# A change to a kernel

A Trainium2 kernel in raw Bass. Each change is traced through the code before it is run; then its result is given, and at the end why.

## The inputs

From the reference program:

~~~python
kernel_name = 'mk_vit_tower_postln_d2_tok_img1024_r4_68bce4'
~~~

The reference program's inputs, by name, type and shape:

~~~text
x: float32 [16, 3, 96, 96]
L0_tok_W: float32 [768, 256]
L0_tok_b: float32 [256]
L0_attn_Wq: float32 [256, 256]
L0_attn_Wk: float32 [256, 256]
L0_attn_Wv: float32 [256, 256]
L0_attn_Wo: float32 [256, 256]
L0_attn_bo: float32 [256]
L0_attn_rel_emb: float32 [32, 16]
L0_ffn_gate_w: bfloat16 [32, 256]
L0_ffn_bias: float32 [32]
L0_ffn_W1: bfloat16 [32, 256, 128]
L0_ffn_W3: bfloat16 [32, 256, 128]
L0_ffn_W2: bfloat16 [32, 128, 256]
L0_ffn_sw1: bfloat16 [128, 256]
L0_ffn_sw3: bfloat16 [128, 256]
L0_ffn_sw2: bfloat16 [256, 128]
L1_attn_w_qkv: float32 [768, 256]
L1_attn_w_out: float32 [256, 256]
L1_attn_b_out: float32 [256]
L1_ffn_phi_w: float32 [2048, 256]
L1_ffn_phi_b: float32 [2048]
L1_ffn_expert_w: float32 [64, 256, 256]
L1_ffn_expert_b: float32 [64, 256]
~~~

## The kernel

This version passes the check below. Parts that the changes do not touch are left out, as marked.

~~~python
from contextlib import ExitStack
import concourse.bass as bass
from concourse import mybir
ALU = mybir.AluOpType
ACT = mybir.ActivationFunctionType
AX = mybir.AxisListType
F32 = mybir.dt.float32
F16 = mybir.dt.float16
BF16 = mybir.dt.bfloat16
U32 = mybir.dt.uint32
P = 128
NIMG, SEQ = 16, 36
TOK = NIMG * SEQ
D = 256
KD = D // P
TILES = -(-TOK // P)
TPAD = TILES * P
LAST = TOK - (TILES - 1) * P
HEADS, DH = 16, 16
HH = HEADS // KD
GROUP = NIMG // 2
GT = GROUP * SEQ
SLOT = 64
# ... lines 24 to 27 left out
SE, SP = 64, 32
NP_ = SE * SP
NPT = NP_ // P
HALF = NP_ // 2
EPS = 1e-5
# ... lines 33 to 48 left out
CF_W = _at
# ... lines 50 to 53 left out
CB_W = _at + _at % 2
class Chain:
# ... lines 56 to 63 left out
    def link(self, ins):
        self.need(self.mark(ins))
def build(nc, a, out):
    ctx = ExitStack()
    with ctx:
# ... lines 69 to 72 left out
        bank = [ctx.enter_context(nc.psum_tensor(f"bank{i}", [P, 512], F32)) for i in range(8)]
        cf = sb("cf", [P, CF_W])
        cb = sb("cb", [P, CB_W], BF16)
# ... lines 76 to 87 left out
        hT = sb("hT", [P, KD, TPAD])
        xhi = sb("xhi", [P, KD, TPAD], F16)
        xlo = sb("xlo", [P, KD, TPAD], F16)
        stats = sb("stats", [P, 8, 6])
        mv = sb("mv", [P, 8, 2])
        ln = sb("ln", [P, 5, 8])
# ... lines 94 to 100 left out
        def carve(at, *shape):
            n = 1
            for s in shape:
                n *= s
            v = r1[:, at:at + n]
            assert at + n <= R1, (at, shape)
            if len(shape) > 1:
                names = "abcdef"[:len(shape)]
                v = v.rearrange("p (" + " ".join(names) + ") -> p " + " ".join(names),
                                **{x: s for x, s in zip(names[1:], shape[1:])})
            return v
        patches = carve(0, PATCH_K, TOK)
        tokw = carve(PATCH_K * TOK, PATCH_K, D)
        BD = carve(0, 4, GROUP, HH, SEQ)
        at = 4 * GROUP * HH * SEQ
        Vbd = carve(at, NIMG, HEADS // 2, 32); at += NIMG * HEADS // 2 * 32
        xTi = carve(at, KD, NIMG, SLOT); at += KD * NIMG * SLOT
        pads = carve(at, 2, KD, NIMG, SLOT); at += 2 * KD * NIMG * SLOT
# ... lines 119 to 126 left out
        at = low
        Qs = carve(at, 2, 4, GT); at += 8 * GT
        rt = carve(at, 2, 2, GT)
        E1 = carve(at, 3, 2, 2, 4, SEQ); at += 12 * 4 * SEQ
        dn1 = xhi[:, 0, 0:8 * SEQ].bitcast(F32).rearrange("p (a b) -> p a b", a=2)
        at = 0
# ... lines 133 to 147 left out
        at = 0
        L = carve(at, TILES, NP_); at += TILES * NP_
        phib = carve(at, NP_); at += NP_
        ebr = carve(at, 2, D); at += 2 * D
        Eb = carve(at, 4, HALF)
        CT = carve(at, 2, NPT, P); at += 2 * NPT * P
# ... lines 154 to 160 stand in the diff
        AGAIN = EW_SLOTS + AW_SLOTS + PHI_SLOTS
        def expert_at(e, n=1):
# ... lines 163 to 171 left out
        def s(name):
            if name not in S:
                S[name] = sem(name)
            return S[name]
# ... lines 176 to 183 left out
        for n in ("hT_mm hT_sb h_tr h_res xTi_ok zero_ok bias_mm bias_ok relp_ok "
                  "q_mm q_sb k_mm kbd_ok kbd_act v_mm v_sb_a v_sb_d sc_mm sc_free mx_ok sub_ok exp_ok rs_ok p_ok "
# ... lines 186 to 193 stand in the diff
        def tiles(t):
            return P if t < TILES - 1 else LAST
        def rows(b, t):
            return bank[b + t // 2][:, (t % 2) * D:(t % 2 + 1) * D]
        def piece(g, dh):
            return dh * 2 + g
        @block.sync
        def _(sp):
# ... lines 202 to 204 left out
            sp.dma_start(cf[:, :], a["cf"]).then_inc(s("ld_const"), 16)
            sp.dma_start(cb[:, :], a["cb"]).then_inc(s("ld_const"), 16)
# ... lines 207 to 217 left out
            for k in range(KD):
# ... lines 219 to 225 stand in the diff
            sp.wait_ge(s("g_st"), 16)
# ... lines 227 to 231 left out
            sp.dma_start(attn_b[:, :], a["bo1"].partition_broadcast(P)).then_inc(s("ld_bo1"), 16)
# ... lines 233 to 240 left out
            def slot_bias(n):
                for j in range(4):
                    sp.dma_start(ebr[32 * j:32 * j + 32, n % 2, :],
                                 a["expert_b"][4 * n + j].partition_broadcast(32)).then_inc(ld_eb[n % 2], 16)
# ... lines 245 to 266 left out
        def _(pe):
            mm = nc.tensor.matmul
            def proj(b, w, g, dh, src=hT):
                for k in range(KD):
# ... lines 271 to 280 stand in the diff
            def out_proj(w, signal):
                for t in range(TILES):
                    for k in range(KD):
                        m = mm(rows(0, t), oT[:, k, t * P:(t + 1) * P], aw[:, w, k, :],
                               start=(k == 0), stop=(k == KD - 1), skip_group_check=True)
                    m.then_inc(s(signal), 1)
            def turn(base):
# ... lines 288 to 294 stand in the diff
                pe.wait_ge(ld_patch[k], 32)
# ... lines 296 to 323 left out
            for dh in range(KD):
                for g in range(2):
# ... lines 326 to 345 stand in the diff
                    for im in range(2):
                        img = 2 * i + im
                        m = mm(bank[2 * (i % 2) + dh][64 * im:64 * im + 64, 0:HH * SEQ], pads[:, 0, dh, img, :],
                               BD[:, piece(img // GROUP, dh), img % GROUP].rearrange("p a b -> p (a b)"),
                               start=True, stop=True, skip_group_check=True)
# ... lines 351 to 356 stand in the diff
                    m = nc.tensor.transpose(bank[4 + hp // 4][:, (hp % 4) * P:(hp % 4 + 1) * P],
                                            Pb[:, i % 2, hp].rearrange("p a b -> p (a b)"), ident)
                m.then_inc(s("tr_mm"), 1)
            def apply0(i):
# ... lines 361 to 363 left out
                for im in range(2):
                    for hp in range(HEADS // 2):
                        m = mm(bank[6 + i % 2][32 * (hp % 4):32 * (hp % 4) + 32,
                                              (hp // 4) * 2 * SEQ + im * SEQ:(hp // 4) * 2 * SEQ + (im + 1) * SEQ],
                               Vbd[:, 2 * i + im, hp, :], PT[:, i % 2, hp, im, :],
                               start=True, stop=True, skip_group_check=True)
                m.then_inc(s("av_mm"), 1)
# ... lines 371 to 376 stand in the diff
                    apply0(i - 3)
# ... lines 378 to 381 left out
            pe.wait_ge(s("lnT_sb"), 2)
# ... lines 383 to 432 left out
            for u in range(UNITS + MOE_LAG):
# ... lines 434 to 438 left out
                if u >= MOE_LAG:
# ... lines 440 to 460 stand in the diff
                if st == 0:
                    pe.wait_ge(s("rope_ok"), 8)
                    pe.wait_ge(s("qk_act"), 8)
# ... lines 464 to 470 stand in the diff
                for kind in range(2):
                    bd = BD[:, 2 * (u % 2) + kind]
                    for im in range(2):
# ... lines 474 to 479 left out
                m.then_inc(s("s1_mm"), 1)
            def apply1(st):
                u, j = st // 4, st % 4
                g, dh = u // 2, u % 2
                pe.wait_ge(s("e1m_ok"), st + 1)
                if st >= 2:
                    pe.wait_ge(s("o1_ok"), st - 1)
                for hp in range(4):
                    to = bank[4 + 2 * (st % 2)][32 * hp:32 * hp + 32, :]
# ... lines 489 to 493 left out
                m.then_inc(s("av1_mm"), 1)
            for st in range(18):
                if st < 16:
                    scores1(st)
                if st >= 2:
# ... lines 499 to 505 stand in the diff
            def logits(u):
                hf, t = u // TILES, u % TILES
                for q in range(2):
                    n = 2 * u + q
                    if n >= 4:
                        pe.wait_ge(s("l_sb"), n - 3)
# ... lines 512 to 515 left out
                    m.then_inc(s("l_mm"), 1)
            def gather(u):
                hf, t = u // TILES, u % TILES
                pe.wait_ge(s("nD"), u + 1)
                if u == TILES:
                    pe.wait_ge(s("xt_sb"), 4)
# ... lines 522 to 534 left out
            def slots_out(n):
                pe.wait_ge(s("xtT_sb"), n + 1)
                if n >= 2:
                    pe.wait_ge(s("yt_sb"), n - 1)
                for e in range(4 * n, 4 * n + 4, EW_DMA):
                    i = e // EW_DMA
                    pe.wait_ge(ld_ew[i % len(ld_ew)], 16 * (i // len(ld_ew) + 1))
                for k in range(KD):
                    for j in range(4):
                        e = 4 * n + j
                        m = mm(bank[2 + n % 2][32 * j:32 * j + 32, 0:D], XTt[:, n % 2, k, 32 * j:32 * j + 32],
                               expert_at(e)[:, 0, k, :], start=(k == 0), stop=(k == KD - 1), skip_group_check=True)
                m.then_inc(s("yt_mm"), 1)
# ... lines 548 to 558 left out
            def combine(t):
                pe.wait_ge(s("ct_sb"), 4 * (t + 1))
                if t == 0:
                    pe.wait_ge(s("yt_sb"), NPT)
                    pe.wait_ge(s("xtT_sb"), NPT)
# ... lines 564 to 570 left out
            def slots(n0, n1):
                for n in range(n0, n1 + 1):
                    if n < n1:
                        slots_in(n)
                    if n > n0:
                        slots_out(n - 1)
# ... lines 577 to 586 stand in the diff
                if t < TILES:
                    turn_weights(t)
                combine(t - 1)
# ... lines 590 to 601 stand in the diff
                m.then_inc(s(signal), 1)
            def std(n, width):
                act.wait_ge(s("var_ok"), n)
                A(ln[:, 1, 0:width], ln[:, 0, 0:width], ACT.Sqrt).then_inc(s("std_ok"), 1)
# ... lines 606 to 611 left out
            for i in range(4):
                dh, g = i // 2, i % 2
                act.wait_ge(s("q_mm"), i + 1)
                if i == 0:
# ... lines 616 to 627 stand in the diff
                    act.wait_ge(s("av_mm"), i - 1)
                for b in range(2):
                    m = A(PT[:, i % 2, 4 * b:4 * b + 4],
                          bank[4 + b][:, :].rearrange("p (h i q) -> p h i q", h=4, i=2)[:, :, :, 0:SEQ], ACT.Copy)
                m.then_inc(s("pt_ok"), 1)
            for i in range(PAIRS + 2):
                if i < PAIRS:
                    act.wait_ge(s("sub_ok"), i + 1)
                    A(S0[:, i % 3], S0[:, i % 3], ACT.Exp).then_inc(s("exp_ok"), 1)
                if i >= 2:
                    evac_pt(i - 2)
            std(1, TILES)
# ... lines 640 to 647 stand in the diff
            def unit(u):
# ... lines 649 to 655 left out
            def high(u):
# ... lines 657 to 660 left out
                A(parts[:, u % PARTS, 0, 0:n], act_m[:, u % 3, 0:n], ACT.Copy).then_inc(s("hi_ok"), 1)
            def middle(u):
                act.wait_ge(s("rest_ok"), u + 1)
                n = unit(u)[1]
                A(parts[:, u % PARTS, 1, 0:n], act_r[:, u % 2, 0:n], ACT.Copy).then_inc(s("mid_ok"), 1)
            for u in range(UNITS + 2):
                if u < UNITS:
                    silu(u)
                if u == 1:
                    act.wait_ge(s("gT_mm"), 1)
                    A(gT[0:NEXP, 0:4 * P], bank[7][0:NEXP, :], ACT.Copy).then_inc(s("gT_sb"), 1)
                    A(gT[0:NEXP, 4 * P:TPAD], bank[0][0:NEXP, 0:P], ACT.Copy).then_inc(s("gT_sb"), 1)
                if 1 <= u <= UNITS:
                    high(u - 1)
                if u >= 2:
# ... lines 676 to 699 stand in the diff
                    act.wait_ge(s("av1_mm"), st - 2)
                for kind in range(2):
                    m = A(E1[:, st % 3, kind].rearrange("p a b c -> p (a b c)"),
                          bank[2 * (st % 2) + kind][:, 0:288], ACT.Exp, scale=SCALE)
# ... lines 704 to 713 stand in the diff
            def slots_tanh(n):
                act.wait_ge(s("xln"), n + 1)
                A(Xs[:, n, :], Xs[:, n, :], ACT.Tanh).then_inc(s("xtan"), 1)
            def slots_turned(n):
                act.wait_ge(s("xtT_mm"), n + 1)
                if n >= 2:
# ... lines 720 to 733 stand in the diff
                    if t >= 2 and b == 0:
                        act.wait_ge(s("y_mm"), t - 1)
                    A(CT[:, t % 2, 4 * b:4 * b + 4].rearrange("p a b -> p (a b)"), bank[4 + b][:, :],
                      ACT.Copy).then_inc(s("ct_sb"), 1)
# ... lines 738 to 748 stand in the diff
                weights_turned(t)
            std(4, TILES)
        @block.vector
        def _(dve):
            V = nc.vector
            ch = Chain(dve, s("dve_chain"))
            link = ch.link
            def layernorm(n0, signal, counts, k_last):
                added = []
                for b in range(3):
                    dve.wait_ge(s(signal), counts[b])
# ... lines 760 to 766 left out
                for t in range(TILES):
                    m = V.bn_aggr(mv[:, t, :], stats[:, t, :])
                link(m)
                rstd(n0, TILES, "var_ok", "std_ok")
# ... lines 771 to 776 stand in the diff
                    m = V.bn_stats(stats[:, t, :], h[:, t, :])
# ... lines 778 to 791 stand in the diff
                m.then_inc(s(signal), 1)
            def expand(to, src):
                return V.tensor_tensor(to, src.unsqueeze(2).broadcast_to([P, GROUP, HH, SEQ]),
                                       c["head"].unsqueeze(1).unsqueeze(3).broadcast_to([P, GROUP, HH, SEQ]),
                                       ALU.mult)
            V.memset(hT[:, :, TOK:TPAD], 0.0).then_inc(s("hT_zero"), 1)
# ... lines 798 to 813 left out
            for i in range(3):
                dve.wait_ge(s("h_tr"), i + 1)
                w = 2 if i < 2 else 1
                V.tensor_tensor(h[:, 2 * i:2 * i + w, :],
# ... lines 818 to 830 stand in the diff
                    dve.wait_ge(s("p_ok"), i - 2)
# ... lines 832 to 837 left out
                V.tensor_reduce(sm0[:, i % 3, 0, :], S0[:, i % 3], AX.X, ALU.max).then_inc(s("mx_ok"), 1)
# ... lines 839 to 845 left out
                              bank[6 + i % 2][:, 0:4 * SEQ].rearrange("p (a b) -> p a b", a=KD)).then_inc(s("oT_ok"), 1)
# ... lines 847 to 862 stand in the diff
                                 ALU.add))
# ... lines 864 to 884 left out
            def product(u):
# ... lines 886 to 889 left out
                V.tensor_tensor(act_p[:, u % 2, 0:n], bank[4 + 2 * (u % 2)][:, 0:n], act_s[:, u % 2, 0:n],
                                ALU.mult).then_inc(s("p1_ok"), 1)
            def rest(u):
                n = CHUNKS[u % 2][1]
                dve.wait_ge(s("hi_ok"), u + 1)
                V.tensor_tensor(act_r[:, u % 2, 0:n], act_m[:, u % 3, 0:n], parts[:, u % PARTS, 0, 0:n],
                                ALU.subtract).then_inc(s("rest_ok"), 1)
            def low_part(u):
                n = CHUNKS[u % 2][1]
                dve.wait_ge(s("mid_ok"), u + 1)
                V.tensor_tensor(parts[:, u % PARTS, 2, 0:n], act_r[:, u % 2, 0:n], parts[:, u % PARTS, 1, 0:n],
                                ALU.subtract).then_inc(s("parts_ok"), 1)
            for u in range(UNITS + 2):
# ... lines 903 to 905 left out
                    low_part(u - 2)
# ... lines 907 to 930 stand in the diff
                u, j = st // 4, st % 4
                g, dh = u // 2, u % 2
                dve.wait_ge(s("av1_mm"), st + 1)
                link(V.reciprocal(dn1[:, st % 2, :], bank[5 + 2 * (st % 2)][:, 0:2 * SEQ]))
# ... lines 935 to 955 stand in the diff
                                     ALU.add))
                link(V.reciprocal(smC[:, t, 1, :], smC[:, t, 1, :]))
                V.tensor_tensor(L[:, t, :].rearrange("p (n s) -> p n s", s=SP),
                                L[:, t, :].rearrange("p (n s) -> p n s", s=SP),
                                smC[:, t, 1, :].unsqueeze(1).broadcast_to([P, SE, SP]),
                                ALU.mult).then_inc(s("nC"), 1)
            def add_d(u):
                hf, t = u // TILES, u % TILES
                if u == 0:
                    dve.wait_ge(s("ld_phib"), 16)
                for q in range(2):
                    o = hf * HALF + q * 512
                    dve.wait_ge(s("l_mm"), 2 * u + q + 1)
                    V.tensor_tensor(L[:, t, o:o + 512], bank[(2 * u + q) % 4][:, :], phib[:, o:o + 512],
                                    ALU.add).then_inc(s("l_sb"), 1)
                dve.wait_ge(s("l_sb"), 2 * u + 2)
                V.tensor_reduce(smD[:, u % 2, 0, :],
                                L[:, t, hf * HALF:(hf + 1) * HALF].rearrange("p (n s) -> p n s", s=SP), AX.X,
                                ALU.max).then_inc(s("mD"), 1)
            def sum_d(u):
                dve.wait_ge(s("eD"), u + 1)
                if u >= 2:
                    dve.wait_ge(s("nD"), u - 1)
                link(V.tensor_reduce(smD[:, u % 2, 1, :], Eb[:, u % 4].rearrange("p (n s) -> p n s", s=SP), AX.X,
                                     ALU.add))
                V.reciprocal(smD[:, u % 2, 1, :], smD[:, u % 2, 1, :]).then_inc(s("rD"), 1)
            def slots_stats(hf):
                dve.wait_ge(s("xt_mm"), TILES * (hf + 1))
                for b in range(4):
                    V.tensor_scalar(Xs[:, 8 * hf + 2 * b:8 * hf + 2 * b + 2, :],
# ... lines 986 to 1004 stand in the diff
                    dve.wait_ge(ld_eb[n % 2], 64 * (n // 2 + 1))
                    V.tensor_tensor(Yt[:, n, :], bank[2 + n % 2][:, 0:D], ebr[:, n % 2, :], ALU.add)\
                        .then_inc(s("yt_sb"), 1)
            for u in range(2 * TILES + 1):
                if u == TILES + 2:
# ... lines 1010 to 1023 stand in the diff
            for t in range(2, TILES):
                sum_c(t)
            for t in range(TILES):
                k = tiles(t)
                dve.wait_ge(s("y_mm"), t + 1)
                V.tensor_tensor(h[0:k, t, :], bank[t % 2][0:k, 0:D], h[0:k, t, :], ALU.add).then_inc(s("y_sb"), 1)
# ... lines 1030 to 1033 left out
            for t in range(TILES):
                V.tensor_scalar(h[:, t, :], h[:, t, :], mv[:, t, 0:1], ln[:, 2, t:t + 1], ALU.subtract,
                                ALU.mult).then_inc(s("fin_ok"), 1)
        @block.gpsimd
        def _(pool):
            G = nc.gpsimd
            pool.wait_ge(s("hT_mm"), 4)
            G.memset(pads[:, 0, :, :, SEQ:SLOT], 0.0).then_inc(s("zero_ok"), 1)
# ... lines 1042 to 1064 left out
            for u in range(UNITS):
# ... lines 1066 to 1069 left out
                if e == 0:
                    G.tensor_copy(act_m[:, u % 3, 0:n], act_p[:, u % 2, 0:n]).then_inc(s("m_ok"), 1)
                    continue
                pool.wait_ge(ld_g[(e - 1) % 3], 16 * ((e - 1) // 3 + 1))
                G.tensor_tensor(act_m[:, u % 3, 0:n], act_p[:, u % 2, 0:n], gbc[:, (e - 1) % 3, t0:t0 + n],
                                ALU.mult).then_inc(s("m_ok"), 1)
            pool.wait_ge(s("w2_used"), UNITS)
            G.memset(pads[:, :, :, :, SEQ:SLOT], 0.0).then_inc(s("zero_ok"), 1)
            G.memset(xTi[:, :, :, SEQ:SLOT], 0.0)
            G.memset(Vbd[:, :, :, :], 0.0).then_inc(s("zero_ok"), 1)
            for dh in range(KD):
# ... lines 1081 to 1101 stand in the diff
                                ALU.mult).then_inc(s("q1p_ok"), 1)
            rotated1(0)
            rotated1(1)
            for st in range(16):
                pool.wait_ge(s("e1_ok"), st + 1)
                v = E1[:, st % 3, 0].rearrange("p a b c -> p (a b) c")
                G.tensor_tensor(v, v, c["keep"].unsqueeze(1).broadcast_to([P, 8, SEQ]), ALU.mult)\
                    .then_inc(s("e1m_ok"), 1)
# ... lines 1110 to 1113 left out
            def sub_d(u):
                hf, t = u // TILES, u % TILES
                pool.wait_ge(s("mD"), u + 1)
                if u >= 4:
                    pool.wait_ge(s("xt_mm"), u - 3)
# ... lines 1119 to 1121 left out
            def norm_d(u):
                pool.wait_ge(s("rD"), u + 1)
                G.tensor_tensor(by_expert(Eb[:, u % 4]), by_expert(Eb[:, u % 4]),
                                smD[:, u % 2, 1, :].unsqueeze(2).broadcast_to([P, HALF // SP, SP]),
                                ALU.mult).then_inc(s("nD"), 1)
            def sub_c(t):
                pool.wait_ge(s("mC"), t + 1)
                pool.wait_ge(s("sD"), TILES + t + 1)
                G.tensor_tensor(by_expert(L[:, t, :]), by_expert(L[:, t, :]),
                                smC[:, t, 0, :].unsqueeze(1).broadcast_to([P, SE, SP]),
                                ALU.subtract).then_inc(s("sC"), 1)
# ... lines 1133 to 1139 left out
            for t in range(1, TILES):
                sub_c(t)
# ... lines 1142 to 1148 stand in the diff
    def f(n):
        return cf[:, CF[n][0]:CF[n][0] + CF[n][1]]
# ... lines 1151 to 1176 left out
def kernel(**inputs):
    import numpy as _np
    import concourse.bacc as _bacc
    from concourse import mybir as _mybir
    from concourse.bass_utils import run_bass_kernel_spmd as _run
# ... lines 1182 to 1189 stand in the diff
        return _np.concatenate(up + [w2], axis=2)
    qkv = i["L1_attn_w_qkv"].T
    q1, k1, v1 = qkv[:, 0:D], qkv[:, D:2 * D], qkv[:, 2 * D:3 * D]
    cf, cb = constants(_np)
    host = {
# ... lines 1195 to 1197 left out
        "bo0": i["L0_attn_bo"], "rel_emb": i["L0_attn_rel_emb"],
        "gate_w": i["L0_ffn_gate_w"].T, "route_b": i["L0_ffn_bias"],
# ... lines 1200 to 1206 stand in the diff
        "cf": cf, "cb": cb.astype(i["L0_ffn_gate_w"].dtype),
    }
# ... lines 1209 to 1218 left out
~~~

## The check

Each version is built for the chip and then run in the instruction-level simulator with its race detector on. The run must end, and the outputs must be finite and agree with the reference within bounds. A version can fail by a data race, a semaphore race, a deadlock, NaN or inf, wrong values, a read of memory that it has not written, or a refusal by the build. The simulator fills memory that was never written with NaN and refuses most reads of bytes that still belong to an earlier tile. The race detector takes semaphore waits and drains, with what follows from them, as order. Queue order serves between TensorE's matmuls and transposes, except in the row-tile case below; on another engine it does not order a compute instruction's write after an earlier compute instruction's read, whatever the distance. It also counts as data races, when nothing orders them, two engines on one PSUM bank and 32-partition quadrant, reads included; two matmuls from different row tiles of one tiling mode into one bank and quadrant; and two Pool instructions in which different Q7 cores both read or both write the same 16 partitions, the cores being counted from each operand's start partition. A wait on an engine's compute instruction covers its earlier compute instructions. Most reads of SBUF or PSUM bytes last written under another tensor's name are refused, padding included.

## Change 1, to the kernel above

~~~diff
--- before.py
+++ after.py
@@ -154,7 +154,7 @@
         XTt = carve(at, 2, KD, P); at += 2 * KD * P
         Yt = carve(at, NPT, D); at += NPT * D
         smD = carve(at, 2, 2, HALF // SP); at += 4 * HALF // SP
-        smC = carve(at, TILES, 2, SP); at += 2 * TILES * SP
+        smC = carve(at, TILES, 3, SP); at += 3 * TILES * SP
         Xs = Yt
         phi_slots = phi[:, :, :].rearrange("p k n -> p (k n)").rearrange("p (s k h) -> p s k h", k=KD, h=D)
         AW_SLOTS, PHI_SLOTS = 6, NP_ // D
@@ -186,8 +186,8 @@
                   "tr_mm pt_ok av_mm oT_ok wo_mm r_ok var_ok std_ok ln_ok lnT_mm lnT_sb "
                   "route_mm route_sc mask_ok pos_mm g_ok gT_mm gT_sb g_st ab_mm silu_ok p1_ok m_ok hi_ok rest_ok "
                   "mid_ok parts_ok w2_used "
-                  "x1T qk_mm qk_act qk_dve rope_ok rope_free x1i q1d_ok q1p_ok v1_mm v1_a v1_d s1_mm e1_ok e1m_ok av1_mm o1_ok "
-                  "wo1_mm l_mm l_sb mD sD eD rD nD xt_mm xt_sb mC sC eC rC nC xvar xstd xln xtan xtT_mm xtT_sb "
+                  "qk_mm qk_act rope_ok x1i q1a_ok q1d_ok q1p_ok v1_mm v1_a v1_d s1_mm e1_ok e1m_ok av1_mm o1_ok "
+                  "wo1_mm pC l_mm l_sb mD sD eD rD nD xt_mm xt_sb mC sC eC rC nC xvar xstd xln xtan xtT_mm xtT_sb "
                   "yt_mm yt_sb ct_mm ct_sb y_mm y_sb fin_ok hT_zero xhi_ok").split():
             s(n)
         block = ctx.enter_context(nc.Block())
@@ -219,7 +219,7 @@
                 sp.dma_start(phi[:, k, :], a["phi_w"][k * P:(k + 1) * P, :]).then_inc(s("ld_phi"), 16)
             sp.wait_ge(s("wo_mm"), TILES)
             sp.wait_ge(s("h_res"), 3)
-            for i, n in enumerate(("wq1", "wqs1", "wk1", "wks1", "wv1", "wo1")):
+            for i, n in enumerate(("wq1", "wk1", "wv1", "wo1")):
                 sp.dma_start(aw[:, i], a[n].rearrange("(k p) n -> p k n", p=P)).then_inc(s("ld_attn1"), 16)
             sp.wait_ge(s("gT_sb"), 2)
             sp.dma_start(gT_dram, gT[0:NEXP, 0:TOK]).then_inc(s("g_st"), 16)
@@ -271,10 +271,10 @@
                     m = mm(bank[b][:, 0:GT], aw[:, w, k, dh * P:(dh + 1) * P], src[:, k, g * GT:(g + 1) * GT],
                            start=(k == 0), stop=(k == KD - 1))
                 return m
-            def values(w, b, signal):
+            def values(w, b, signal, first=0):
                 for j in range(2):
                     for k in range(KD):
-                        m = mm(bank[b][:, j * D:(j + 1) * D],
+                        m = mm(bank[first + b][:, j * D:(j + 1) * D],
                                xTi[:, k, 4 * b + 2 * j:4 * b + 2 * j + 2, :].rearrange("p i t -> p (i t)"),
                                aw[:, w, k, :], start=(k == 0), stop=(k == KD - 1), skip_group_check=True)
                 m.then_inc(s(signal), 1)
@@ -288,7 +288,7 @@
                 for t in range(TILES):
                     pe.wait_ge(s("ln_ok"), base + t + 1)
                     for dh in range(KD):
-                        to = bank[3 + dh][:, t * P:(t + 1) * P] if t < 4 else bank[5][:, dh * P:(dh + 1) * P]
+                        to = bank[3 + dh][:, t * P:(t + 1) * P] if t < 4 else bank[5 + dh][:, 0:P]
                         m = nc.tensor.transpose(to, h[:, t, dh * P:(dh + 1) * P], ident)
                 m.then_inc(s("lnT_mm"), 1)
             for k in range(PATCH_K):
@@ -326,20 +326,17 @@
                     proj(piece(g, dh), 0, g, dh).then_inc(s("q_mm"), 1)
             pe.wait_ge(s("h_res"), 3)
             pe.wait_ge(s("bias_ok"), 1)
-            for dh in range(KD):
-                for g in range(2):
+            for g in range(2):
+                for dh in range(KD):
                     proj(4 + piece(g, dh), 1, g, dh).then_inc(s("k_mm"), 1)
-            pe.wait_ge(s("xTi_ok"), 2)
-            for b in range(4):
-                pe.wait_ge(s("q_sb"), b + 1)
-                values(2, b, "v_mm")
             def scores0(i):
                 if i == 0:
                     pe.wait_ge(s("q_sb"), 4)
-                    pe.wait_ge(s("kbd_ok"), 3)
+                    pe.wait_ge(s("kbd_ok"), 1)
                     pe.wait_ge(s("kbd_act"), 1)
-                    pe.wait_ge(s("v_sb_a"), 4)
-                    pe.wait_ge(s("v_sb_d"), 4)
+                if i == GROUP // 2:
+                    pe.wait_ge(s("kbd_ok"), 2)
+                    pe.wait_ge(s("kbd_act"), 2)
                 if i >= 2:
                     pe.wait_ge(s("sc_free"), i - 1)
                 for dh in range(KD):
@@ -351,6 +348,9 @@
                 m.then_inc(s("sc_mm"), 1)
             def turn0(i):
                 pe.wait_ge(s("p_ok"), i + 1)
+                if i == 0:
+                    pe.wait_ge(s("v_sb_a"), 4)
+                    pe.wait_ge(s("v_sb_d"), 4)
                 if i >= 1:
                     pe.wait_ge(s("pt_ok"), i)
                 for hp in range(HEADS // 2):
@@ -371,6 +371,13 @@
             for i in range(PAIRS + 3):
                 if i < PAIRS:
                     scores0(i)
+                if i == 1:
+                    pe.wait_ge(s("xTi_ok"), 2)
+                    for b in range(4):
+                        pe.wait_ge(s("kbd_ok"), 1 + b % 2)
+                        if b >= 2:
+                            pe.wait_ge(s("kbd_act"), b - 1)
+                        values(2, b, "v_mm", 4)
                 if 2 <= i < PAIRS + 2:
                     turn0(i - 2)
                 if i >= 3:
@@ -440,21 +447,14 @@
                     down(u - MOE_LAG)
             turn(TILES)
             pe.wait_ge(s("lnT_sb"), 4)
-            pe.wait_ge(s("ld_attn1"), 96)
+            pe.wait_ge(s("ld_attn1"), 64)
             for n in range(8):
                 g, dh = n % 2, (n // 2) % 2
-                if n >= 4:
-                    pe.wait_ge(s("qk_act"), n - 3)
-                    pe.wait_ge(s("qk_dve"), n - 3)
-                for w in range(2):
-                    m = proj(2 * (n % 4) + w, 2 * (n // 4) + w, g, dh)
-                m.then_inc(s("qk_mm"), 1)
+                proj(n, n // 4, g, dh).then_inc(s("qk_mm"), 1)
             pe.wait_ge(s("x1i"), 2)
             for b in range(4):
-                if b % 2 == 0:
-                    pe.wait_ge(s("qk_act"), 5 + b // 2)
-                    pe.wait_ge(s("qk_dve"), 5 + b // 2)
-                values(4, b, "v1_mm")
+                pe.wait_ge(s("qk_act"), b + 1)
+                values(2, b, "v1_mm")
             def scores1(st):
                 u, j = st // 4, st % 4
                 g, dh = u // 2, u % 2
@@ -464,7 +464,7 @@
                     pe.wait_ge(s("v1_a"), 4)
                     pe.wait_ge(s("v1_d"), 4)
                 if j == 0:
-                    pe.wait_ge(s("q1d_ok"), u + 1)
+                    pe.wait_ge(s("q1a_ok" if u < 2 else "q1d_ok"), u % 2 + 1)
                     pe.wait_ge(s("q1p_ok"), u + 1)
                 if st >= 2:
                     pe.wait_ge(s("e1_ok"), st - 1)
@@ -499,7 +499,7 @@
                     apply1(st - 2)
             pe.wait_ge(s("o1_ok"), 16)
             pe.wait_ge(s("e1_ok"), 16)
-            out_proj(5, "wo1_mm")
+            out_proj(3, "wo1_mm")
             turn(2 * TILES)
             pe.wait_ge(s("lnT_sb"), 6)
             pe.wait_ge(s("ld_phi"), 32)
@@ -577,10 +577,11 @@
             for u in range(2 * TILES + 2):
                 if u < 2 * TILES:
                     logits(u)
+                if u == 2 * TILES:
+                    pe.wait_ge(s("l_sb"), 4 * TILES)
+                    slots(0, NPT // 2)
                 if u >= 2:
                     gather(u - 2)
-            pe.wait_ge(s("l_sb"), 4 * TILES)
-            slots(0, NPT // 2)
             turn_weights(0)
             slots(NPT // 2, NPT)
             for t in range(1, TILES + 1):
@@ -590,12 +591,12 @@
         @block.scalar
         def _(act):
             A = nc.scalar.activation
-            def scaled_copies(to, src, n, width):
+            def scaled_copies(to, src):
                 for hd in range(HH):
                     m = A(to[:, :, hd, :], src, ACT.Copy, scale=c["head"][:, hd:hd + 1])
                 return m
-            def values_evac(b, im, signal):
-                v = bank[b][64 * im:64 * im + 64, :].rearrange("p (j h a d) -> p j h a d", j=2, a=2, d=DH)
+            def values_evac(b, im, signal, first=0):
+                v = bank[first + b][64 * im:64 * im + 64, :].rearrange("p (j h a d) -> p j h a d", j=2, a=2, d=DH)
                 for par in range(2):
                     to = Vbd[64 * par:64 * par + 64, 4 * b:4 * b + 4].rearrange("p (j i) h d -> p j i h d", i=2)
                     m = A(to[:, :, im, :, DH * par:DH * par + DH], v[:, :, :, par, :], ACT.Copy)
@@ -616,12 +617,13 @@
                     act.wait_ge(s("zero_ok"), 4)
                 A(pads[:, 0, dh, g * GROUP:(g + 1) * GROUP, 0:SEQ],
                   bank[i][:, 0:GT].rearrange("p (i t) -> p i t", i=GROUP), ACT.Copy, scale=SCALE).then_inc(s("q_sb"), 1)
-            act.wait_ge(s("k_mm"), 4)
-            scaled_copies(BD[:, 3], bank[7][:, 0:GT].rearrange("p (i t) -> p i t", i=GROUP), 0, 0)\
-                .then_inc(s("kbd_act"), 1)
-            for j in range(4):
-                act.wait_ge(s("v_mm"), j + 1)
-                values_evac(j, 0, "v_sb_a")
+            for g in range(2):
+                act.wait_ge(s("k_mm"), 2 * g + 2)
+                scaled_copies(BD[:, piece(g, 1)], bank[4 + piece(g, 1)][:, 0:GT].rearrange("p (i t) -> p i t", i=GROUP))\
+                    .then_inc(s("kbd_act"), 1)
+            for b in range(4):
+                act.wait_ge(s("v_mm"), b + 1)
+                values_evac(b, 0, "v_sb_a", 4)
             def evac_pt(i):
                 act.wait_ge(s("tr_mm"), i + 1)
                 if i >= 2:
@@ -640,8 +642,7 @@
             act.wait_ge(s("lnT_mm"), 1)
             for dh in range(KD):
                 A(xhi[:, dh, 0:4 * P], bank[3 + dh][:, :], ACT.Copy)
-                m = A(xhi[:, dh, 4 * P:TPAD], bank[5][:, dh * P:(dh + 1) * P], ACT.Copy)
-            m.then_inc(s("xhi_ok"), 1)
+                A(xhi[:, dh, 4 * P:TPAD], bank[5 + dh][:, 0:P], ACT.Copy).then_inc(s("xhi_ok"), 1)
             act.wait_ge(s("route_mm"), 1)
             A(rsc[:, 1], bank[7][:, 0:TILES * NEXP].rearrange("p (t e) -> p t e", t=TILES),
               ACT.Sigmoid).then_inc(s("route_sc"), 1)
@@ -676,24 +677,28 @@
                     middle(u - 2)
             std(2, TILES)
             act.wait_ge(s("lnT_mm"), 2)
-            for dh in range(KD):
-                A(hT[:, dh, 0:4 * P], bank[3 + dh][:, :], ACT.Copy)
-                m = A(hT[:, dh, 4 * P:TPAD], bank[5][:, dh * P:(dh + 1) * P], ACT.Copy)
-                m.then_inc(s("lnT_sb"), 1)
+            A(hT[:, 0, 0:4 * P], bank[3][:, :], ACT.Copy)
+            A(hT[:, 0, 4 * P:TPAD], bank[5][:, 0:P], ACT.Copy).then_inc(s("lnT_sb"), 1)
+            def plain1(u):
+                src = Qs[:, 1, u, :].rearrange("p (i t) -> p i t", i=GROUP)
+                scaled_copies(BD[:, 2 * u + 1], src).then_inc(s("q1a_ok"), 1)
             for n in range(8):
                 g, dh = n % 2, (n // 2) % 2
-                act.wait_ge(s("qk_dve"), n + 1)
-                src = bank[2 * (n % 4)][:, 0:GT]
+                act.wait_ge(s("qk_mm"), n + 1)
+                src = bank[n][:, 0:GT]
                 if n < 4:
                     A(Qs[:, 1, 2 * g + dh, :], src, ACT.Copy).then_inc(s("qk_act"), 1)
                 else:
                     if n == 4:
+                        act.wait_ge(s("qk_act"), 4)
+                        plain1(0)
                         act.wait_ge(s("zero_ok"), 6)
                     A(pads[:, 1, dh, g * GROUP:(g + 1) * GROUP, 0:SEQ], src.rearrange("p (i t) -> p i t", i=GROUP),
                       ACT.Copy).then_inc(s("qk_act"), 1)
             for j in range(4):
                 act.wait_ge(s("v1_mm"), j + 1)
                 values_evac(j, 0, "v1_a")
+            plain1(1)
             for st in range(16):
                 act.wait_ge(s("s1_mm"), st + 1)
                 if st >= 3:
@@ -704,10 +709,8 @@
                 m.then_inc(s("e1_ok"), 1)
             std(3, TILES)
             act.wait_ge(s("lnT_mm"), 3)
-            for dh in range(KD):
-                A(hT[:, dh, 0:4 * P], bank[3 + dh][:, :], ACT.Copy)
-                m = A(hT[:, dh, 4 * P:TPAD], bank[5][:, dh * P:(dh + 1) * P], ACT.Copy)
-                m.then_inc(s("lnT_sb"), 1)
+            A(hT[:, 0, 0:4 * P], bank[3][:, :], ACT.Copy)
+            A(hT[:, 0, 4 * P:TPAD], bank[5][:, 0:P], ACT.Copy).then_inc(s("lnT_sb"), 1)
             def exp_c(t):
                 act.wait_ge(s("sC"), t + 1)
                 A(L[:, t, :], L[:, t, :], ACT.Exp).then_inc(s("eC"), 1)
@@ -720,14 +723,15 @@
                     act.wait_ge(s("yt_mm"), n - 1)
                 A(XTt[:, n % 2].rearrange("p a b -> p (a b)"), bank[n % 2][:, 0:D], ACT.Copy).then_inc(s("xtT_sb"), 1)
             def slots(hf):
-                act.wait_ge(s("xvar"), hf + 1)
-                A(ln[:, 1, 0:8], ln[:, 0, 0:8], ACT.Sqrt).then_inc(s("xstd"), 1)
                 n0 = hf * NPT // 2
                 for n in range(n0 - 2, n0 + NPT // 2):
                     if n >= n0:
                         slots_turned(n)
                     if n + 2 < n0 + NPT // 2:
                         slots_tanh(n + 2)
+            def slots_std(hf):
+                act.wait_ge(s("xvar"), hf + 1)
+                A(ln[:, 1, 0:8], ln[:, 0, 0:8], ACT.Sqrt).then_inc(s("xstd"), 1)
             def weights_turned(t):
                 for b in range(4):
                     act.wait_ge(s("ct_mm"), 4 * t + b + 1)
@@ -738,11 +742,14 @@
             for u in range(2 * TILES):
                 act.wait_ge(s("sD"), u + 1)
                 A(Eb[:, u % 4, :], Eb[:, u % 4, :], ACT.Exp).then_inc(s("eD"), 1)
+                if u == 2 * TILES - 3:
+                    slots_std(0)
+            slots(0)
             exp_c(0)
-            slots(0)
+            weights_turned(0)
+            slots_std(1)
+            slots(1)
             exp_c(1)
-            weights_turned(0)
-            slots(1)
             for t in range(1, TILES):
                 if t + 1 < TILES:
                     exp_c(t + 1)
@@ -771,6 +778,10 @@
                 for t in range(TILES):
                     V.tensor_scalar(h[:, t, :], h[:, t, :], mv[:, t, 0:1], ln[:, 2, t:t + 1], ALU.subtract,
                                     ALU.mult).then_inc(s("ln_ok"), 1)
+            def turned(n):
+                dve.wait_ge(s("lnT_mm"), n)
+                V.tensor_copy(hT[:, 1, 0:4 * P], bank[4][:, :])
+                V.tensor_copy(hT[:, 1, 4 * P:TPAD], bank[6][:, 0:P]).then_inc(s("lnT_sb"), 1)
             def statistics(t0, n, after):
                 ch.need(after)
                 for t in range(t0, t0 + n):
@@ -778,14 +789,17 @@
                 ch.link(m)
             def rstd(n, w, sv, ss):
                 V.tensor_scalar(ln[:, 0, 0:w], mv[:, 0:w, 1], EPS, None, ALU.add).then_inc(s(sv), 1)
+                newton(n, w, ss, sv, n)
+            def newton(n, w, ss, sv, nv):
+                dve.wait_ge(s(sv), nv)
                 dve.wait_ge(s(ss), n)
                 link(V.reciprocal(ln[:, 2, 0:w], ln[:, 1, 0:w]))
                 link(V.tensor_tensor(ln[:, 3, 0:w], ln[:, 2, 0:w], ln[:, 2, 0:w], ALU.mult))
                 link(V.tensor_tensor(ln[:, 3, 0:w], ln[:, 3, 0:w], ln[:, 0, 0:w], ALU.mult))
                 link(V.tensor_scalar(ln[:, 3, 0:w], ln[:, 3, 0:w], -0.5, 1.5, ALU.mult, ALU.add))
                 link(V.tensor_tensor(ln[:, 2, 0:w], ln[:, 2, 0:w], ln[:, 3, 0:w], ALU.mult))
-            def values_evac(b, im, signal):
-                v = bank[b][64 * im:64 * im + 64, :].rearrange("p (j h a d) -> p j h a d", j=2, a=2, d=DH)
+            def values_evac(b, im, signal, first=0):
+                v = bank[first + b][64 * im:64 * im + 64, :].rearrange("p (j h a d) -> p j h a d", j=2, a=2, d=DH)
                 for par in range(2):
                     to = Vbd[64 * par:64 * par + 64, 4 * b:4 * b + 4].rearrange("p (j i) h d -> p j i h d", i=2)
                     m = V.tensor_copy(to[:, :, im, :, DH * par:DH * par + DH], v[:, :, :, par, :])
@@ -818,13 +832,10 @@
                                 bank[4 + i % 2][:, 0:w * D].rearrange("p (t d) -> p t d", t=w),
                                 attn_b[:, :].unsqueeze(1).broadcast_to([P, w, D]), ALU.add).then_inc(s("h_res"), 1)
             dve.wait_ge(s("hT_mm"), 4)
-            for i in range(3):
-                dve.wait_ge(s("k_mm"), i + 1)
-                expand(BD[:, i], bank[4 + i][:, 0:GT].rearrange("p (i t) -> p i t", i=GROUP)).then_inc(s("kbd_ok"), 1)
-            dve.wait_ge(s("zero_ok"), 4)
-            for j in range(4):
-                dve.wait_ge(s("v_mm"), j + 1)
-                values_evac(j, 1, "v_sb_d")
+            for g in range(2):
+                dve.wait_ge(s("k_mm"), 2 * g + 1)
+                expand(BD[:, piece(g, 0)], bank[4 + piece(g, 0)][:, 0:GT].rearrange("p (i t) -> p i t", i=GROUP))\
+                    .then_inc(s("kbd_ok"), 1)
             def add0(i):
                 dve.wait_ge(s("sc_mm"), i + 1)
                 if i >= 3:
@@ -847,16 +858,21 @@
             for i in range(PAIRS + 4):
                 if i < PAIRS:
                     add0(i)
+                if i == 1:
+                    dve.wait_ge(s("zero_ok"), 4)
+                    for b in range(4):
+                        dve.wait_ge(s("v_mm"), b + 1)
+                        values_evac(b, 1, "v_sb_d", 4)
                 if 1 <= i <= PAIRS:
                     sum0(i - 1)
                 if i >= 4:
                     out0(i - 4)
             layernorm(1, "wo_mm", (2, 4, 5), P)
             dve.wait_ge(s("lnT_mm"), 1)
-            dve.wait_ge(s("xhi_ok"), 1)
             for dh in range(KD):
+                dve.wait_ge(s("xhi_ok"), dh + 1)
                 V.tensor_tensor(xlo[:, dh, 0:4 * P], bank[3 + dh][:, :], xhi[:, dh, 0:4 * P], ALU.subtract)
-                V.tensor_tensor(xlo[:, dh, 4 * P:TPAD], bank[5][:, dh * P:(dh + 1) * P], xhi[:, dh, 4 * P:TPAD],
+                V.tensor_tensor(xlo[:, dh, 4 * P:TPAD], bank[5 + dh][:, 0:P], xhi[:, dh, 4 * P:TPAD],
                                 ALU.subtract).then_inc(s("lnT_sb"), 1)
             dve.wait_ge(s("route_sc"), 1)
             link(V.tensor_tensor(rsc[:, 2], rsc[:, 1], route_b[:, :].unsqueeze(1).broadcast_to([P, TILES, NEXP]),
@@ -907,24 +923,30 @@
                 if 1 <= u <= UNITS:
                     rest(u - 1)
             layernorm(2, "w2_used", (UNITS,) * 3, LAST)
+            turned(2)
+            swap = [i ^ 1 for i in range(32)]
+            def by_image(v):
+                return v.rearrange("p (i t) -> p i t", i=GROUP)
             for n in range(8):
-                dve.wait_ge(s("qk_mm"), n + 1)
-                if n >= 2:
-                    dve.wait_ge(s("rope_ok"), n - 1)
-                for w, tab in ((0, "cos"), (1, "sin")):
-                    m = V.tensor_tensor(rt[:, n % 2, w].rearrange("p (i t) -> p i t", i=GROUP),
-                                        bank[2 * (n % 4) + w][:, 0:GT].rearrange("p (i t) -> p i t", i=GROUP),
-                                        c[tab].unsqueeze(1).broadcast_to([P, GROUP, SEQ]), ALU.mult)
-                m.then_inc(s("qk_dve"), 1)
+                g, dh = n % 2, (n // 2) % 2
+                dve.wait_ge(s("qk_act"), n + 1)
+                if n < 4:
+                    src, to = by_image(Qs[:, 1, 2 * g + dh, :]), by_image(Qs[:, 0, 2 * g + dh, :])
+                else:
+                    src, to = (pads[:, kind, dh, g * GROUP:(g + 1) * GROUP, 0:SEQ] for kind in (1, 0))
+                if n == 4:
+                    dve.wait_ge(s("zero_ok"), 6)
+                swapped, turned_x = by_image(rt[:, n % 2, 0]), by_image(rt[:, n % 2, 1])
+                V.tensor_tensor(turned_x, src, c["cos"].unsqueeze(1).broadcast_to([P, GROUP, SEQ]), ALU.mult)
+                link(V.stream_shuffle(swapped, src, swap))
+                link(V.tensor_tensor(swapped, swapped, c["sin"].unsqueeze(1).broadcast_to([P, GROUP, SEQ]), ALU.mult))
+                V.tensor_tensor(to, turned_x, swapped, ALU.add).then_inc(s("rope_ok"), 1)
             dve.wait_ge(s("zero_ok"), 6)
             for j in range(4):
                 dve.wait_ge(s("v1_mm"), j + 1)
                 values_evac(j, 1, "v1_d")
             def plain1(u):
-                if u >= 2:
-                    dve.wait_ge(s("s1_mm"), 4 * (u - 1))
-                if u == 0:
-                    dve.wait_ge(s("qk_act"), 4)
+                dve.wait_ge(s("s1_mm"), 4 * (u - 1))
                 expand(BD[:, 2 * (u % 2) + 1], Qs[:, 1, u, :].rearrange("p (i t) -> p i t", i=GROUP))\
                     .then_inc(s("q1d_ok"), 1)
             def out1(st):
@@ -935,21 +957,24 @@
                 o = (g * GROUP + 2 * j) * SEQ
                 V.tensor_tensor(oT[:, dh, o:o + 2 * SEQ], bank[4 + 2 * (st % 2)][:, 0:2 * SEQ], dn1[:, st % 2, :],
                                 ALU.mult).then_inc(s("o1_ok"), 1)
-            plain1(0)
-            plain1(1)
             for st in range(17):
                 if st >= 1:
                     out1(st - 1)
-                if st % 4 == 0 and 4 <= st < 12:
+                if st in (4, 8):
                     plain1(st // 4 + 1)
             dve.wait_ge(s("ld_bo1"), 16)
             for t in range(TILES):
                 m = V.tensor_tensor(h[:, t, :], h[:, t, :], attn_b[:, :], ALU.add)
             link(m)
             layernorm(3, "wo1_mm", (2, 4, 5), P)
-            def max_c(t):
-                V.tensor_reduce(smC[:, t, 0, :], L[:, t, :].rearrange("p (n s) -> p s n", s=SP), AX.X,
-                                ALU.max).then_inc(s("mC"), 1)
+            turned(3)
+            def max_c(t, hf):
+                V.tensor_reduce(smC[:, t, 2 * hf, :],
+                                L[:, t, hf * HALF:(hf + 1) * HALF].rearrange("p (n s) -> p s n", s=SP), AX.X,
+                                ALU.max).then_inc(s("pC"), 1)
+                if hf:
+                    dve.wait_ge(s("pC"), TILES + t + 1)
+                    V.tensor_tensor(smC[:, t, 0, :], smC[:, t, 0, :], smC[:, t, 2, :], ALU.max).then_inc(s("mC"), 1)
             def sum_c(t):
                 dve.wait_ge(s("eC"), t + 1)
                 link(V.tensor_reduce(smC[:, t, 1, :], L[:, t, :].rearrange("p (n s) -> p s n", s=SP), AX.X,
@@ -986,19 +1011,21 @@
                                     bank[4 + b][:, :].rearrange("p (n d) -> p n d", n=2), -33000.0, 65000.0,
                                     ALU.max, ALU.min).then_inc(s("xt_sb"), 1)
                 dve.wait_ge(s("xt_sb"), 4 * (hf + 1))
-            def slots_norm(hf):
+            def slots_variance():
                 for n in range(8):
-                    m = V.bn_stats(stats[:, n, :], Xs[:, 8 * hf + n, :])
+                    m = V.bn_stats(stats[:, n, :], Xs[:, slots_at[0] + n, :])
                 link(m)
                 for n in range(8):
                     m = V.bn_aggr(mv[:, n, :], stats[:, n, :])
                 link(m)
-                rstd(hf + 1, 8, "xvar", "xstd")
+                slots_at[0] += 8
+                V.tensor_scalar(ln[:, 0, 0:8], mv[:, 0:8, 1], EPS, None, ALU.add).then_inc(s("xvar"), 1)
+            slots_at = [0]
+            def slots_norm(hf):
+                newton(hf + 1, 8, "xstd", "xvar", hf + 1)
                 for n in range(8):
-                    m = V.tensor_scalar(Xs[:, 8 * hf + n, :], Xs[:, 8 * hf + n, :], mv[:, n, 0:1], ln[:, 2, n:n + 1],
-                                    ALU.subtract, ALU.mult)
-                    m.then_inc(s("xln"), 1)
-                dve.wait_ge(s("xln"), 8 * (hf + 1))
+                    V.tensor_scalar(Xs[:, 8 * hf + n, :], Xs[:, 8 * hf + n, :], mv[:, n, 0:1], ln[:, 2, n:n + 1],
+                                    ALU.subtract, ALU.mult).then_inc(s("xln"), 1)
             def slots_out(hf):
                 for n in range(hf * NPT // 2, (hf + 1) * NPT // 2):
                     dve.wait_ge(s("yt_mm"), n + 1)
@@ -1010,14 +1037,18 @@
                     slots_stats(0)
                 if u < 2 * TILES:
                     add_d(u)
+                if u == 2 * TILES - 2:
+                    slots_variance()
+                if u == 2 * TILES - 1:
+                    slots_norm(0)
                 if u >= 1:
                     sum_d(u - 1)
-                if u > TILES:
-                    max_c(u - TILES - 1)
-            slots_norm(0)
+                if u < 2 * TILES:
+                    max_c(u % TILES, u // TILES)
+            slots_out(0)
             sum_c(0)
             slots_stats(1)
-            slots_out(0)
+            slots_variance()
             slots_norm(1)
             sum_c(1)
             slots_out(1)
@@ -1081,21 +1112,10 @@
                 pool.wait_ge(s("lnT_sb"), 4)
                 G.tensor_copy(xTi[:, dh, :, 0:SEQ], hT[:, dh, 0:TOK].rearrange("p (i t) -> p i t", i=NIMG))\
                     .then_inc(s("x1i"), 1)
-            for n in range(8):
-                g, dh = n % 2, (n // 2) % 2
-                pool.wait_ge(s("qk_dve"), n + 1)
-                if n < 4:
-                    to = Qs[:, 0, 2 * g + dh, :]
-                    x, y = rt[:, n % 2, 0], rt[:, n % 2, 1]
-                else:
-                    to = pads[:, 0, dh, g * GROUP:(g + 1) * GROUP, 0:SEQ]
-                    x, y = (rt[:, n % 2, w].rearrange("p (i t) -> p i t", i=GROUP) for w in range(2))
-                G.tensor_tensor(to, x, y, ALU.add).then_inc(s("rope_ok"), 1)
             def rotated1(u):
                 if u >= 2:
                     pool.wait_ge(s("s1_mm"), 4 * (u - 1))
-                if u == 0:
-                    pool.wait_ge(s("rope_ok"), 4)
+                pool.wait_ge(s("rope_ok"), (1, 3, 2, 4)[u])
                 src = Qs[:, 0, u, :].rearrange("p (i t) -> p i t", i=GROUP)
                 G.tensor_tensor(BD[:, 2 * (u % 2)], src.unsqueeze(2).broadcast_to([P, GROUP, HH, SEQ]),
                                 c["head"].unsqueeze(1).unsqueeze(3).broadcast_to([P, GROUP, HH, SEQ]),
@@ -1142,7 +1162,7 @@
 def vit_tower(nc, *args):
     build(nc, dict(zip(NAMES, args[:-1])), args[-1])
 NAMES = ["patches", "tok_w", "tok_b", "wq0", "wk0", "wv0", "wo0", "bo0", "rel_emb", "gate_w", "route_b", "moe_w",
-         "wq1", "wqs1", "wk1", "wks1", "wv1", "wo1", "bo1", "phi_w", "phi_b", "expert_w", "expert_b", "cf", "cb"]
+         "wq1", "wk1", "wv1", "wo1", "bo1", "phi_w", "phi_b", "expert_w", "expert_b", "cf", "cb"]
 def constants(np):
     cf = np.zeros((P, CF_W), np.float32)
     cb = np.zeros((P, CB_W), np.float32)
@@ -1182,8 +1202,6 @@
     i = {n: _np.asarray(v) for n, v in inputs.items()}
     side = int(round(SEQ ** 0.5))
     px = 16
-    def partners(w):
-        return w.reshape(D, D // 2, 2)[:, :, ::-1].reshape(D, D)
     def expert(w1, w3, w2):
         n = w1.shape[0]
         up = [w.reshape(n, KD, P, P).transpose(0, 2, 1, 3).reshape(n, P, KD * P) for w in (w1, w3)]
@@ -1200,7 +1218,7 @@
         "moe_w": _np.concatenate([
             expert(i["L0_ffn_sw1"].T[None], i["L0_ffn_sw3"].T[None], i["L0_ffn_sw2"].T[None]),
             expert(i["L0_ffn_W1"], i["L0_ffn_W3"], i["L0_ffn_W2"])]),
-        "wq1": q1, "wqs1": partners(q1), "wk1": k1, "wks1": partners(k1), "wv1": v1,
+        "wq1": q1, "wk1": k1, "wv1": v1,
         "wo1": i["L1_attn_w_out"].T, "bo1": i["L1_attn_b_out"],
         "phi_w": i["L1_ffn_phi_w"].T, "phi_b": i["L1_ffn_phi_b"],
         "expert_w": i["L1_ffn_expert_w"], "expert_b": i["L1_ffn_expert_b"],
~~~

### Trace

1. Diff, in order.
- `smC` grows from 2 to 3 planes per tile.
- Semaphores: `qk_dve`, `x1T`, `rope_free` go; `q1a_ok`, `pC` come.
- Four layer-1 weights in `aw[0..3]`, `ld_attn1` 64.
- `values` and `values_evac` gain a first bank.
- `turn` puts tile 4 in banks 5 and 6.
- Layer-0 k order becomes g-major; v moves to banks 4-7 after `scores0(1)`.
- Layer-1 q/k projections take banks 0-7, once each.
- First slot half moves before `gather(8)`.
- ACT: k copies for two pieces, half of the hT evacuation, `plain1`, `slots_std`.
- DVE: `turned`, `newton`, rotation by `stream_shuffle`, split `max_c`, `slots_variance`.
- Pool: loses the rotation adds; `rotated1` waits per piece. Host drops the partner weights.

2. Space. `smC` adds 160 fp32, 640 bytes. Printed terms of its arena: L 10240, phib 2048, ebr 512, Eb 4096, XTt 512, Yt 4096, smD 128, smC 480, sum 22112. BD 9216, Vbd 4096, xTi 2048, pads 4096 reach 19456. If `low` stands there, Qs and E1 reach 23488, past `smC`. The line setting `low` is left out; nothing printed shows an overflow.

3. Layer-0 keys. `k_mm` counts 1..4 are banks 4, 6, 5, 7. DVE waits 1 and 3, reading banks 4 and 5 into BD[0], BD[1]. ACT waits 2 and 4, reading banks 6 and 7 into BD[2], BD[3]. `scores0(0..3)` uses pieces 0 and 2, covered by the first counts; `i == 4` starts images 8 and up and waits for 2 and 2. Every group image is covered.

4. Values in banks 4-7: can one land on unread keys? b=0 waits `kbd_ok` 1 (bank 4), b=1 `kbd_ok` 2 (bank 5), b=2 `kbd_act` 1 (bank 6), b=3 `kbd_act` 2 (bank 7). ACT evacuates partitions 0-63, DVE 64-127, different quadrants. `turn0(0)` waits `v_sb_a` 4 and `v_sb_d` 4 before writing banks 4 and 5; `apply0` follows on 6 and 7. For progress, DVE does `add0(0)`, `add0(1)`, then waits `v_mm`; PE issues `scores0(0)`, `scores0(1)` with no `sc_free` wait, then values. No cycle.

5. `turn`. dh=0 uses banks 3 and 5, dh=1 banks 4 and 6. For the router, DVE waits `xhi_ok` dh+1, so it reads 3 and 5 while ACT may read 4 and 6. In turns 2 and 3 ACT reads 3 and 5, DVE 4 and 6. Each engine increments `lnT_sb` once, giving 4 and then 6; those waits need both. The unmarked first copy is covered by the increment on the second. hT's older readers are PE, plus Pool's `xTi_ok` and `x1i` copies that PE waited for.

6. Layer-1 weights: 4 DMAs of 16 make 64. `proj(n, n // 4)` takes slot 0 for q, 1 for k; values 2, out_proj 3. All agree. Bank n is read by ACT alone, and `values(2, b)` waits `qk_act` b+1. `scores1(0)` waits `qk_act` 8, so banks 4-7 are free for `apply1`.

7. Rotation. n=0: DVE waits `qk_act` 1, writes `turned_x` in rt[0,1], shuffles into rt[0,0], links, multiplies by sin, links, adds into Qs[0,0]. The first link wait also covers `turned_x`. Does n=2 overwrite rt[:,0] while n=0's add reads? The links of n=1 stand between, and a wait on a DVE instruction covers earlier ones. For n=7, source pads[:,1], target pads[:,0], same shape [P,8,36]. The swap `i ^ 1` stays within 32 partitions and matches the reversed column pairs of `partners`, with the signed sin table unchanged. The Trainium skill lists STREAM_SHUFFLE as a 32-way permute on the Vector engine; operands are fp32 SBUF from partition 0. E1 shares rt's bytes, yet its first write follows `s1_mm` 1, which follows `rope_ok` 8.

8. `rope_ok` 1,2,3,4 produce Qs pieces 0,2,1,3. Pool's waits (1,3,2,4) for u=0..3 match. ACT's `plain1(0)` waits `qk_act` 4, writes BD[1]; `plain1(1)` writes BD[3]. PE waits `q1a_ok` 1 and 2, then `q1d_ok` 1 and 2 for u=2,3. DVE overwrites BD[1] after `s1_mm` 4 and BD[3] after 8. These counts close the reuse.

9. Column maximum. `pC` reaches 5 over the first half; for t=0 of the second it becomes 6, and the wait is TILES+t+1 = 6; for t=4 it is 10. Raw logits are complete by the `l_sb` wait in `add_d`, and `sub_c` rewrites L only after `mC`. smC[:,t,0] and [:,t,2] are both written before their maximum.

10. Statistics moved. Does ACT block in `slots_std(0)` after `eD` 8? It needs `xvar` 1 from DVE at u=8, after `add_d(8)`. PE reaches `logits(8)` after `gather(5)`, which needs `nD` 6 and `xt_sb` 4. DVE gave `xt_sb` 4 at u=7, after `gather(4)`. `sum_d(6)` at u=7 needs only `eD` 7 and `nD` 5. DVE then computes variance, and `sum_d(7)` uses `eD` 8, already issued. At u=9 `newton` gets `xstd` 1; `sum_d(8)` needs `eD` 9, available once ACT moves on.

11. The `xln` wait is removed. Could `slots_variance` for half 1 overwrite mv while half 0 is normalised? `sum_d(8)` links right after `slots_norm(0)`, so those reads have finished. After `slots_norm(1)`, `sum_c(1)` links before Yt writes. `newton` waits for `xvar` before reading ln[:,0]. `slots_at` gives 0, then 8.

12. PE at u=10 waits `l_sb` 20, freeing banks 0-3, and runs slots 0-7 while gathers hold 4-7. Tanh follows ACT's u=9, needing `sD` 10; `sub_d(9)` wants `xt_mm` 6, met by `gather(5)`, not by gather 8. DVE reaches `slots_out(0)` after `sum_d(9)`, so `yt_sb` flows. CT aliases Eb, but ACT writes CT after `ct_mm`, behind gather 9. ACT's `weights_turned(0)` precedes `slots_std(1)`; PE's `turn_weights(0)` needs `nC` 1, from `sum_c(0)` after `exp_c(0)`. DVE then runs `slots_stats(1)`; no cycle. The head of `turn_weights` is left out.

13. Weighing: no printed fault was found. The riskiest new access is the reuse of rt in the DVE rotation, closed by the `link(V.stream_shuffle(swapped, src, swap))` of the iteration between. Left-out waits and the arena sizes remain the uncertainty; a pass is forecast.

Verdict before the run: it passes the check (chance of passing: 82 in 100).

### Result

The version deadlocked.

~~~text
DeadlockException: Deadlock detected!
simulate(): machine quiescent with 8 timeline(s) still parked — deadlock:
  Core 0: DVE waits for ACT, ACT waits for PE, PE waits for DVE.
  Core 0: DVE is stuck at I-5132 (TensorReduce, kernel.py:980): eC (Sem227) is 1 and must be >= 2. ACT I-3928 (Activation, kernel.py:716) would add 1, but comes 10 instructions after I-3912, where ACT is stuck; 3 more instructions would add to it.
  Core 0: ACT is stuck at I-3912 (EventSemaphore, just before kernel.py:724): xtT_mm (Sem234) is 12 and must be >= 13. PE I-2821 (Matmult, kernel.py:533) would add 1, but comes 11 instructions after I-2809, where PE is stuck; 3 more instructions would add to it.
  Core 0: PE is stuck at I-2809 (EventSemaphore, just before kernel.py:545): yt_sb (Sem237) is 8 and must be >= 9. DVE I-5139 (TensorTensor, kernel.py:1033) would add 1, but comes 4 instructions after I-5132, where DVE is stuck; 7 more instructions would add to it.
  Core 0: PL is stuck at I-5666 (EventSemaphore, just after kernel.py:1150): barrier_Pool_Activation_PE_DVE_SP_gather (Sem96) is 0 and must be >= 4. ACT I-5657 (Drain, just after kernel.py:606) would add 1, but comes 36 instructions after I-3912, where ACT is stuck; 3 more instructions would add to it.
  Core 0: SP is stuck at I-260 (DMACopy, kernel.py:243): yt_sb (Sem237) is 8 and must be >= 9. DVE I-5139 (TensorTensor, kernel.py:1033) would add 1, but comes 4 instructions after I-5132, where DVE is stuck; 7 more instructions would add to it.
~~~

## Trying a fix

DVE stands in `sum_c(1)`: `eC` is 1 and needs 2. ACT would give it in `exp_c(1)`, but stands in `slots(1)`, where `slots_turned(12)` needs `xtT_mm` 13. PE stands in `slots_out(10)`, whose wait is `yt_sb` n-1 = 9; its next transposes follow. `yt_sb` 9 is the first add of DVE's `slots_out(1)`, queued behind `sum_c(1)`. The change moved ACT's `exp_c(1)` from before `slots(1)` to after it and left DVE's `sum_c(1)` before `slots_out(1)`. A repair must issue `exp_c(1)` before `slots(1)`. After `slots_std(1)` it mirrors DVE, where `slots_norm(1)` precedes `sum_c(1)`; delaying `sum_c(1)` would also break the cycle, but reorders a sequence the change kept. The first half is consistent: `slots(0)` precedes `exp_c(0)`, `slots_out(0)` precedes `sum_c(0)`.

~~~diff
--- before.py
+++ after.py
@@ -749,6 +749,6 @@
             weights_turned(0)
             slots_std(1)
+            exp_c(1)
             slots(1)
-            exp_c(1)
             for t in range(1, TILES):
                 if t + 1 < TILES:
~~~

Pool had reached the final barrier, so every `sub_c` was done and `exp_c(1)` has its `sC` 2. Then `eC` 2 frees `sum_c(1)`, `slots_out(1)` raises `yt_sb`, and PE and ACT proceed through the second half. Counts and buffers stay as they are; DVE still waits for `eC` before touching L of tile 1. The remaining risk is a race or wrong values that the deadlock hid, in the rotation or the combine tail, but the printed orders there hold. Chance of passing: 88 in 100.

The patched version passed the check.

The run confirms that issuing `exp_c(1)` before `slots(1)` removes the deadlock, and the check found no second fault behind it; the patched version was not run on a chip. The patch cures the fault and gives up only having ACT's second slot half ahead of `exp_c(1)`. "A repair must issue `exp_c(1)` before `slots(1)`" is too strong: as the same cause says, DVE's `sum_c(1)` could be delayed past `slots_out(1)` instead.

## Why change 1 failed

The rule comes from the code and the message: each engine's printed program stops at an unmet wait, and these waits form a cycle. The change altered DVE's order elsewhere (`slots_out(0)` moved), but the part that matters, `sum_c(1)` before `slots_out(1)`, is that of the passing kernel, where ACT's `exp_c(1)` stood ahead of the second slot half and protected it. The Trainium skill's page on debugging hangs lists an unsatisfiable set of semaphore waits as a cause of hangs, so a chip would hang too (not run).

The trace in hindsight. Step 12 went wrong. It said "DVE then runs `slots_stats(1)`; no cycle." It followed ACT as far as `weights_turned(0)` before `slots_std(1)`, and DVE as far as `slots_stats(1)`, and assumed that the rest of the second half ran freely. Step 11 had even named `sum_c(1)` after `slots_norm(1)`, but asked only about overwriting, never who supplies its `eC` count.

The diff shows it. ACT's `exp_c(1)` is a context line, so it looks untouched, but `weights_turned(0)` and `slots(1)`, with the new `slots_std(1)`, now stand ahead of it. DVE's context line `sum_c(1)` still precedes `slots_out(1)`. Tracing the second slot half on PE, ACT and DVE together, row by row, would have shown the cycle.

The layer-0 and layer-1 counts in steps 3 to 9, and the first-half count in step 10, hold on a recount.

To carry over. When a change reorders calls on one engine, take each semaphore raised by a call that now comes later than another, find its waiter on the other engines, and check that nothing now issued ahead of the call needs, directly or through a further engine, what stands after that waiter. Do this for every half or trip, not only the first.
